# A change to a kernel

A Trainium2 kernel in raw Bass. Each change is traced through the code before it is run; then its result is given, and at the end why.

## The inputs

From the reference program:

~~~python
kernel_name = 'mk_vit_tower_postln_d1_tok_img2048_r4_3fd0f7'
~~~

The reference program's inputs, by name, type and shape:

~~~text
x: float32 [16, 256, 64, 2]
L0_tok_log_dt: float32 [256]
L0_tok_log_w_real: float32 [256, 64]
L0_tok_w_imag: float32 [256, 64]
L0_attn_ln_w: float32 [512]
L0_attn_ln_b: float32 [512]
L0_attn_W_in: float32 [512, 1536]
L0_attn_W_out: float32 [512, 512]
L0_ffn_w1: float32 [2048, 512]
L0_ffn_g1: float32 [512]
L0_ffn_w2: float32 [2048, 512]
L0_ffn_g2: float32 [512]
L0_ffn_w3: float32 [512, 2048]
L0_ffn_g3: float32 [2048]
~~~

## The kernel

This version passes the check below. Parts that the changes do not touch are left out, as marked.

~~~python
from contextlib import ExitStack
import numpy as np
import concourse.bass as bass
from concourse import mybir
F32 = mybir.dt.float32
F16 = mybir.dt.float16
I32 = mybir.dt.int32
ALU = mybir.AluOpType
ACT = mybir.ActivationFunctionType
AX = mybir.AxisListType
P = 128
B, S, D = 16, 256, 512
N = 64
HEADS, DH = 16, 32
HID = 2048
KD = D // P
LB = 8
LA = D // LB
MAGIC = 1.5 * 2.0 ** 23
TWO_PI = 2.0 * np.pi
LN_EPS = 1e-5
def shape_constants():
# ... lines 23 to 41 left out
    rot = DH // 2
# ... lines 43 to 47 left out
    one_hot = np.zeros((HEADS, HEADS, S))
    one_hot[np.arange(HEADS), np.arange(HEADS)] = 1.0
    return {
        "c_mats": mats.astype(np.float32),
        "c_steps": np.broadcast_to(steps, (P, 3, 8)).astype(np.float32).copy(),
# ... lines 53 to 57 left out
class Chain:
    def __init__(self, eng, sem, base=0):
        self.eng, self.sem, self.n, self.base = eng, sem, 0, base
    def did(self, ins):
        ins.then_inc(self.sem, 1)
        self.n += 1
        return self.n
    def link(self, ins):
        self.did(ins)
        self.eng.wait_ge(self.sem, self.base + self.n)
def s4d_phase(nc, ps, X, mats, io):
# ... lines 69 to 71 left out
    with ExitStack() as ctx:
        def sb(name, shape, dt=F32):
            return ctx.enter_context(nc.sbuf_tensor(name, shape, dt))
# ... lines 75 to 83 left out
        O = X[:].rearrange("p c t l -> p (c t l)").rearrange("p (c b g) -> p c b g", c=B, b=LB)
# ... lines 85 to 88 left out
        with ExitStack() as pre:
# ... lines 90 to 107 left out
            with nc.Block() as block:
                @block.sync
                def _(sp):
# ... lines 111 to 114 left out
                    sp.dma_start(lg[:, 0, :], io["L0_tok_log_dt"].rearrange("(o h) -> o h", o=1).broadcast_to([P, S])).then_inc(s_load, 16)
# ... lines 116 to 121 left out
                def _(pe):
                    pe.wait_ge(s_load, 8 * 16)
                    pe.wait_ge(s_dup, 1)
                    for q in range(2):
                        for hb in range(2):
                            src = wdup[:, q, hb].rearrange("p n r -> p (n r)")
                            ins = pe.transpose(ps[:, q, hb * P:(hb + 1) * P], src, mats[:, 0, :])
                    ins.then_inc(s_wT, 1)
                    for c4 in range(4):
                        pe.wait_ge(s_lc, 4 * 16)
                        for hb in range(2):
# ... lines 133 to 135 left out
                            for c in range(4):
                                ins = pe.transpose(ps[:, 2 + j % 4, c * P:(c + 1) * P], craw[:, 4 * c4 + c, hb, :], mats[:, 0, :])
                            ins.then_inc(s_pe, 1)
# ... lines 139 to 177 left out
                def _(dve):
# ... lines 179 to 185 left out
                    L(ts(kf[:], lg[:], 1.4426950408889634, MAGIC, ALU.mult, ALU.add))
                    L(ts(kf[:], kf[:], -MAGIC, None, ALU.add))
# ... lines 188 to 196 left out
                    th, ang, rho, sin_, half, tanh_, turn, cm1, e1, nr, ni, den, g1, g2 = [x[:] for x in sm]
                    L(tt(th, wi[:], dt, ALU.mult))
                    L(ts(turn, th, 1 / TWO_PI, MAGIC, ALU.mult, ALU.add))
                    L(ts(turn, turn, -MAGIC, None, ALU.add))
# ... lines 201 to 215 left out
                    L(stt(out=cm1, in0=half, scalar=-2.0, in1=half, op0=ALU.mult, op1=ALU.mult))
# ... lines 217 to 231 left out
                    for s in range(3):
# ... lines 233 to 235 left out
                        L(ts(km[:], ph[:], cols[:, 0:1], MAGIC, ALU.add, ALU.add))
                        L(stt(out=km[:], in0=km[:], scalar=-MAGIC, in1=ph[:], op0=ALU.add, op1=ALU.subtract))
# ... lines 238 to 251 left out
        with ExitStack() as mn:
# ... lines 253 to 261 left out
            with nc.Block() as block:
# ... lines 263 to 299 left out
                def _(pe):
                    def step(i, k, warm):
# ... lines 302 to 306 left out
                        for h in range(HC):
                            half = slice(LA * (h % 2), LA * (h % 2) + LA)
                            out = ps[half, k, (h // 2) * P:(h // 2) * P + P]
                            pe.matmul(out, rr[:, k, h, :], t1[:, k, h].rearrange("p c b -> p (c b)"), start=True, stop=False, skip_group_check=True)
                            ins = pe.matmul(out, rr[:, k, h, :], t2[:, k, h].rearrange("p c b -> p (c b)"), start=False, stop=True, skip_group_check=True)
                        ins.then_inc(s_mm, 1)
# ... lines 313 to 318 left out
                    for c in range(B):
                        for q in range(2):
# ... lines 321 to 323 left out
                            for b in range(4):
                                ins = pe.transpose(ps[:, bank, b * P:(b + 1) * P], O[:, c, 4 * q + b, :], mats[:, 0, :])
                            ins.then_inc(s_tp, 1)
# ... lines 327 to 346 left out
def attention_weights(nc, ps, io, wi_hi, wi_lo, wo_hi, wo_lo, bias, unq, uno):
    with ExitStack() as ctx:
        def sb(name, shape, dt=F32):
            return ctx.enter_context(nc.sbuf_tensor(name, shape, dt))
        def sem(name):
            return ctx.enter_context(nc.semaphore(name))
        wi = sb("wi_raw", [P, KD, 3 * D])
        wo = sb("wo_raw", [P, KD, D])
        lnw, lnb = sb("lnw", [P, KD]), sb("lnb", [P, KD])
        lnb_b = sb("lnb_b", [P, KD, P])
        rowmax = sb("rowmax", [P, KD])
        rowmax_o = sb("rowmax_o", [P, KD])
        aw = sb("aw", [P, KD])
# ... lines 360 to 364 left out
        sc = sb("w_sc", [P, KD])
# ... lines 366 to 369 left out
        with nc.Block() as block:
# ... lines 371 to 378 left out
            def _(pe):
                pe.wait_ge(w_bias_cols, KD)
                for n in range(3):
                    for k in range(KD):
                        ins = pe.matmul(ps[:, n, :], lnb_b[:, k, :], wi[:, k, n * D:(n + 1) * D], start=(k == 0), stop=(k == KD - 1))
                ins.then_inc(w_bias_done, 1)
# ... lines 385 to 389 left out
            def _(act):
                act.wait_ge(w_scaled, 1)
                for k in range(KD):
# ... lines 393 to 397 left out
            def _(dve):
# ... lines 399 to 402 left out
                for k in range(KD):
# ... lines 404 to 406 left out
                for k in range(KD):
# ... lines 408 to 425 left out
                for k in range(KD):
                    ts(wi[:, k, :], wi[:, k, :], sc[:, k:k + 1], None, ALU.mult).then_inc(w_scaled, 1)
                    ts(wo[:, k, :], wo[:, k, :], s_o, None, ALU.mult).then_inc(w_scaled, 1)
                    dve.wait_ge(w_hi, 2 * k + 1)
                    dve.wait_ge(w_scaled, 2 * k + 2)
                    L(tt(wi_lo[:, k, :], wi[:, k, :], wi_hi[:, k, :], ALU.subtract))
                    dve.wait_ge(w_hi, 2 * k + 2)
                    L(tt(wo_lo[:, k, :], wo[:, k, :], wo_hi[:, k, :], ALU.subtract))
def attention_phase(nc, ps, X, mats, io):
    SCALE = 1.0 / float(np.sqrt(DH))
    ROT = DH // 2
    KM = 96
    with ExitStack() as ctx:
        def sb(name, shape, dt=F32):
            return ctx.enter_context(nc.sbuf_tensor(name, shape, dt))
        def sem(name):
            return ctx.enter_context(nc.semaphore(name))
        wi_hi, wi_lo = sb("wi_hi", [P, KD, 3 * D], F16), sb("wi_lo", [P, KD, 3 * D], F16)
        wo_hi, wo_lo = sb("wo_hi", [P, KD, D], F16), sb("wo_lo", [P, KD, D], F16)
        bias = sb("qkv_bias", [P, 3, D])
        unq, uno = sb("unq", [P, 1]), sb("uno", [P, 1])
        attention_weights(nc, ps, io, wi_hi, wi_lo, wo_hi, wo_lo, bias, unq[:], uno[:])
        rope = sb("rope", [P, 3, 2, ROT // 2])
        ident16 = sb("ident16", [P, P], F16)
        ones = sb("ones", [P, DH])
        half = sb("minus_half", [P, 2])
        xh = sb("xh", [P, 2, D])
        xT_hi, xT_lo = sb("xT_hi", [P, KD, S], F16), sb("xT_lo", [P, KD, S], F16)
        qk = sb("qk", [P, 2, 2, D])
        ro1, ro2 = sb("ro1", [P, 2, 2 * HEADS, ROT // 2, 2]), sb("ro2", [P, 2, 2 * HEADS, ROT // 2, 2])
        V = sb("V", [P, 2, D])
        qs = sb("qs", [P, 2, HEADS, 3, DH], F16)
        ks = sb("ks", [P, 2, HEADS, 3, DH], F16)
        QT, KT = sb("QT", [P, HEADS, S], F16), sb("KT", [P, HEADS, S], F16)
        mneg = sb("mneg", [P, 2, HEADS], F16)
        mrow = sb("mrow", [P, S], F16)
        PT = sb("PT", [P, 4, 2, 2, S])
        rinv = sb("rinv", [P, 2, S])
        cf = sb("cf", [P, 2, S])
        CT_hi, CT_lo = sb("CT_hi", [P, 4, S], F16), sb("CT_lo", [P, 4, S], F16)
        z = sb("z", [P, 2, D])
        st1, mv1, ve1, rs1, rx1 = (sb(n, s) for n, s in (("st1", [P, 2, 6]), ("mv1", [P, 2, 2]), ("ve1", [P, 2]), ("rs1", [P, 2]), ("rx1", [P, 2])))
        st2, mv2, ve2, rs2 = (sb(n, s) for n, s in (("st2", [P, 2, 6]), ("mv2", [P, 2, 2]), ("ve2", [P, 2]), ("rs2", [P, 2])))
        PAIRS = [slice(0, 2), slice(2, 4)]
        RING0, CTX0 = 4, 6
        a_const, a_set = sem("a_const"), sem("a_set")
        ring_full = [sem("ring_full0"), sem("ring_full1")]
        ring_free = [sem("ring_free0"), sem("ring_free1")]
        a_stat, a_pow1, a_rx, a_xh, a_xhi = (sem(n) for n in ("a_stat", "a_pow1", "a_rx", "a_xh", "a_xhi"))
        a_rope, a_hi, a_lo, a_dup = sem("a_rope"), sem("a_hi"), sem("a_lo"), sem("a_dup")
        a_max, a_red, a_mT, a_m1, a_mrow = sem("a_max"), sem("a_red"), sem("a_mT"), sem("a_m1"), sem("a_mrow")
        a_st, a_exp, a_pv, a_inv, a_ctx, a_chi, a_clo = (sem(n) for n in ("a_st", "a_exp", "a_pv", "a_inv", "a_ctx", "a_chi", "a_clo"))
        a_stat2, a_pow2, a_h = sem("a_stat2"), sem("a_pow2"), sem("a_h")
# ... lines 479 to 500 left out
            def of(self, name, t):
                return RING0 + t, t, 0
        def bank16(bank):
            return ps[:, bank, :].bitcast(F16)
        def run(eng, it):
            it(-1, False, True, True, False)
            it(0, True, True, True, False)
            with eng.Fori(1, B - 2) as c:
                it(c, True, True, True, True)
            it(B - 2, True, True, False, True)
            it(B - 1, True, False, False, True)
        with nc.Block() as block:
            @block.sync
            def _(sp):
                sp.dma_start(rope[:], io["c_rope"]).then_inc(a_const, 16)
                sp.dma_start(ident16[:], io["c_ident16"]).then_inc(a_const, 16)
                sp.dma_start(KT[KM:KM + HEADS, :, :], io["c_onehot"]).then_inc(a_const, 16)
            @block.gpsimd
            def _(pool):
                pool.memset(ones[:], 1.0).then_inc(a_set, 1)
                pool.memset(half[:], -0.5).then_inc(a_set, 1)
                pool.wait_ge(a_set, 2)
                pool.wait_ge(a_stat, 5)
                pool.tensor_tensor(rs1[:], ve1[:], half[:], ALU.pow).then_inc(a_pow1, 1)
                def it(c, cur, nxt, nn, prev):
# ... lines 526 to 534 stand in the diff
                    if cur:
                        pool.wait_ge(a_stat2, 5 * (c + 1))
                        pool.tensor_tensor(rs2[:], ve2[:], half[:], ALU.pow).then_inc(a_pow2, 1)
                run(pool, it)
            @block.tensor
            def _(pe):
                pe.wait_ge(a_const, 3 * 16)
                pe.wait_ge(a_set, 2)
                def transpose_x(r, b):
                    for t in range(2):
                        bank, s, n = r.of("X", t)
                        if not (isinstance(n, int) and n == 0):
                            pe.wait_ge(ring_free[s], n)
                        pe.wait_ge(a_xh, 2 * b + t + 1)
                        for k in range(KD):
                            ins = pe.transpose(ps[:, bank, k * P:(k + 1) * P], xh[:, t, k * P:(k + 1) * P], mats[:, 0, :])
                        ins.then_inc(ring_full[s], 1)
                def three(out, lhs, rhs):
                    (ah, al), (bh, bl) = lhs, rhs
                    for k in range(KD):
                        pe.matmul(out, ah(k), bh(k), start=(k == 0), stop=False)
                        pe.matmul(out, ah(k), bl(k), start=False, stop=False)
                    for k in range(KD):
                        ins = pe.matmul(out, al(k), bh(k), start=False, stop=(k == KD - 1))
                    return ins
                def project(r, use, t, n):
                    bank, s, m = r.of(*use)
                    pe.wait_ge(ring_free[s], m)
                    tok, cols = slice(t * P, (t + 1) * P), slice(n * D, (n + 1) * D)
# ... lines 564 to 566 left out
                def it(c, cur, nxt, nn, prev):
                    r = Ring(c, cur, nxt, nn)
                    for j in range(8):
                        if cur:
# ... lines 571 to 575 left out
                            for h in range(4):
                                hh = 4 * (j // 2) + h
                                ins = pe.matmul(ps[:, 2 * (j % 2) + h // 2, (h % 2) * S:(h % 2) * S + S],
                                                QT[0:KM, hh, q0:q0 + P], KT[0:KM, hh, :], start=True, stop=True)
                            ins.then_inc(a_max, 1)
                        if nxt and j % 2:
                            project(r, ("E", j // 2), j // 4, (j // 2) % 2)
                    if cur:
# ... lines 584 to 586 left out
                        mbank = bank16(CTX0 + 1)
                        for t in range(2):
                            ins = pe.transpose(mbank[KM:KM + HEADS, t * P:(t + 1) * P], mneg[:, t, :], ident16[:])
                        ins.then_inc(a_mT, 1)
                        pe.wait_ge(a_mrow, c + 1)
                    def context(g):
# ... lines 593 to 600 left out
                        for part in range(2):
                            for kt in range(2):
                                for h in range(4):
                                    hh = 4 * g + h
                                    lhs = V[:, kt, hh * DH:(hh + 1) * DH] if part == 0 else ones[:]
                                    ins = pe.matmul(ps[32 * h:32 * h + 32, bank, part * S:(part + 1) * S], lhs,
                                                    PT[:, (hh // 2) % 4, hh % 2, kt, :], start=(kt == 0), stop=(kt == 1),
                                                    skip_group_check=True)
                        ins.then_inc(a_pv, 1)
                    if cur:
                        for g in range(4):
                            for pr in range(2):
# ... lines 613 to 615 left out
                                for h in range(2):
                                    for kt in range(2):
                                        hh = 2 * y + h
                                        ins = pe.matmul(ps[:, 2 * pr + h, kt * S:(kt + 1) * S], KT[0:KM + HEADS, hh, kt * P:(kt + 1) * P],
                                                        QT[0:KM + HEADS, hh, :], start=True, stop=True)
                                ins.then_inc(a_st, 1)
                            if g:
                                context(g - 1)
                    def stacks(t):
                        pe.wait_ge(a_lo, 4 * (c + 1) + 2 * t + 2)
                        pe.wait_ge(a_dup, 4 * (c + 1) + 2 * t + 2)
                        for i in range(4):
                            bank, s, m = r.of("T", 4 * t + i)
                            pe.wait_ge(ring_free[s], m)
                            src = qs if i < 2 else ks
                            for h in range(8):
                                hh = 8 * (i % 2) + h
                                ins = pe.transpose(bank16(bank)[0:KM, h * P:(h + 1) * P], src[:, t, hh].rearrange("p s d -> p (s d)"), ident16[:])
                            ins.then_inc(ring_full[s], 1)
# ... lines 635 to 654 left out
            def _(act):
                def x_hi(r, b):
                    for t in range(2):
                        bank, s, n = r.of("X", t)
                        act.wait_ge(ring_full[s], n + 1)
                        act.copy(xT_hi[:, :, t * P:(t + 1) * P], ps[:, bank, :].rearrange("p (k q) -> p k q", k=KD)).then_inc(a_xhi, 1)
                def it(c, cur, nxt, nn, prev):
                    r = Ring(c, cur, nxt, nn)
                    def high(t):
                        act.wait_ge(a_rope, 8 * (c + 1) + 4 * t + 4)
                        act.copy(qs[:, t, :, 0, :], qk[:, t, 0, :].rearrange("p (h d) -> p h d", h=HEADS)).then_inc(a_hi, 1)
                        act.copy(ks[:, t, :, 0, :], qk[:, t, 1, :].rearrange("p (h d) -> p h d", h=HEADS)).then_inc(a_hi, 1)
# ... lines 667 to 677 left out
                    def stacks_out(t):
                        for i in range(4):
# ... lines 680 to 682 left out
                            act.copy(dst[0:KM, 8 * (i % 2):8 * (i % 2) + 8, t * P:(t + 1) * P],
                                     bank16(bank)[0:KM, :].rearrange("p (h q) -> p h q", h=8)).then_inc(ring_free[s], 1)
# ... lines 685 to 691 left out
                        high(1)
                    if cur:
                        ctx_high(0)
                        exps(2)
                        ctx_high(1)
                        exps(3)
                    if nxt:
                        stacks_out(0)
                    if cur:
                        ctx_high(2)
                        ctx_high(3)
                    if nxt:
                        stacks_out(1)
                    if nn:
                        x_hi(r, c + 2)
                x_hi(First(), 0)
                run(act, it)
            @block.vector
            def _(dve):
                tt, ts, stt = dve.tensor_tensor, dve.tensor_scalar, dve.scalar_tensor_tensor
                def normalise(b):
                    n = 5 * b
                    if not isinstance(b, int) or b:
                        dve.wait_ge(a_xh, 2 * b)
# ... lines 716 to 721 stand in the diff
                    ts(ve1[:], mv1[:, :, 1], LN_EPS, None, ALU.add).then_inc(a_stat, 1)
                def normalised(b):
                    dve.wait_ge(a_pow1, b + 1)
                    ts(rx1[:], rs1[:], 256.0, None, ALU.mult).then_inc(a_rx, 1)
                    dve.wait_ge(a_rx, b + 1)
                    for t in range(2):
                        ts(xh[:, t, :], X[:, b, t, :], mv1[:, t, 0:1], rx1[:, t:t + 1], ALU.subtract, ALU.mult).then_inc(a_xh, 1)
                def x_lo(r, b):
                    for t in range(2):
                        bank, s, n = r.of("X", t)
                        dve.wait_ge(a_xhi, 2 * b + 1 + t)
                        tt(xT_lo[:, :, t * P:(t + 1) * P], ps[:, bank, :].rearrange("p (k q) -> p k q", k=KD),
                           xT_hi[:, :, t * P:(t + 1) * P], ALU.subtract).then_inc(ring_free[s], 1)
                def it(c, cur, nxt, nn, prev):
                    r = Ring(c, cur, nxt, nn)
                    def row_max(j):
                        dve.wait_ge(a_max, 8 * c + j + 1)
                        dve.tensor_reduce(mneg[:, j % 2, 4 * (j // 2):4 * (j // 2) + 4],
                                          ps[:, PAIRS[j % 2], :].rearrange("p b (h k) -> p (b h) k", h=2), AX.X, ALU.max,
                                          negate=True).then_inc(a_red, 1)
                    def qk_out(j):
                        bank, s, m = r.of("E", j)
# ... lines 744 to 746 left out
                    def rotate(t):
# ... lines 748 to 751 left out
                        rot = qk[:, t].rearrange("p q (h d) -> p (q h) d", d=DH)[:, :, 0:ROT].rearrange("p h (i e) -> p h i e", e=2)
                        o1, o2 = ro1[:, t], ro2[:, t]
                        def table(k):
                            return rope[:, k, t, :].unsqueeze(1).to_broadcast([P, 2 * HEADS, ROT // 2])
                        tt(o1, rot, table(0).unsqueeze(3).to_broadcast([P, 2 * HEADS, ROT // 2, 2]), ALU.mult).then_inc(a_rope, 1)
# ... lines 757 to 760 left out
                    def low(t):
                        for q, (dst, part) in enumerate(((qs, 1), (ks, 2))):
                            dve.wait_ge(a_hi, 4 * (c + 1) + 2 * t + q + 1)
                            tt(dst[:, t, :, part, :], qk[:, t, q, :].rearrange("p (h d) -> p h d", h=HEADS), dst[:, t, :, 0, :],
# ... lines 765 to 781 left out
                    if cur:
                        dve.wait_ge(a_mT, c + 1)
                        dve.tensor_copy(mrow[KM:KM + HEADS, :], bank16(CTX0 + 1)[KM:KM + HEADS, 0:S]).then_inc(a_m1, 1)
                        dve.wait_ge(a_m1, c + 1)
                        dve.tensor_copy(QT[KM:KM + HEADS, :, :], mrow[KM:KM + HEADS, :].unsqueeze(1).to_broadcast([HEADS, HEADS, S])).then_inc(a_mrow, 1)
                    if nxt:
                        rotate(0)
                        low(0)
                    if cur:
                        context_out(0)
                    if nxt:
                        rotate(1)
                        low(1)
                    if cur:
                        context_out(1)
                        context_low(0)
                    if nn:
                        normalise(c + 2)
                    if cur:
                        context_low(1)
                        context_out(2)
                    if nn:
                        normalised(c + 2)
                    if cur:
                        context_out(3)
                        context_low(2)
                        context_low(3)
                    if nxt:
                        for t in range(2):
                            bank, s, m = r.of("V", t)
                            dve.wait_ge(ring_full[s], m + 1)
                            stt(out=V[:, t, :], in0=ps[:, bank, :], scalar=2.0 ** -16, in1=bias[:, 2, :], op0=ALU.mult, op1=ALU.add).then_inc(ring_free[s], 1)
                    if nn:
                        x_lo(r, c + 2)
                    if cur:
                        n = 5 * c
                        for t in range(2):
                            bank, s, m = r.of("O", t)
                            dve.wait_ge(ring_full[s], m + 1)
                            stt(out=z[:, t, :], in0=ps[:, bank, :], scalar=uno[:, 0:1], in1=X[:, c, t, :], op0=ALU.mult, op1=ALU.add).then_inc(ring_free[s], 1)
                        for t in range(2):
                            bank, s, m = r.of("O", t)
# ... lines 824 to 829 stand in the diff
                        ts(ve2[:], mv2[:, :, 1], LN_EPS / 4, None, ALU.add).then_inc(a_stat2, 1)
                def second_norm(b):
                    dve.wait_ge(a_pow2, b + 1)
                    for t in range(2):
                        ts(X[:, b, t, :], z[:, t, :], mv2[:, t, 0:1], rs2[:, t:t + 1], ALU.subtract, ALU.mult).then_inc(a_h, 1)
                    dve.wait_ge(a_h, 2 * b + 2)
                normalise(0)
                normalised(0)
                x_lo(First(), 0)
                run(dve, it)
                second_norm(B - 1)
def ffn_weight_phase(nc, ps, mats, io, w1T, w2T, w3T, atanh):
    PIECE, PIECES = 1024, HID * D // P // 1024
    HALVINGS = 3
    with ExitStack() as ctx:
        def sb(name, shape, dt=F32):
            return ctx.enter_context(nc.sbuf_tensor(name, shape, dt))
        def sem(name):
            return ctx.enter_context(nc.semaphore(name))
        raw = sb("w_raw", [P, 2, PIECES * PIECE])
        tern = sb("w_tern", [P, PIECES * PIECE], F16)
        ident16 = sb("w_ident16", [P, P], F16)
        ones = sb("w_ones", [P, P])
# ... lines 853 to 860 left out
        def bank16(bank):
            return ps[:, bank, :].bitcast(F16)
        def out_of(w, i):
            if w < 2:
                return (w1T, w2T)[w][:, i % KD, (i // KD) * 1024:(i // KD + 1) * 1024]
            return w3T[:, 2 * i:2 * i + 2, :].rearrange("p k o -> p (k o)")
        with nc.Block() as block:
            @block.sync
            def _(sp):
                sp.dma_start(ident16[:], io["c_ident16"]).then_inc(g_id, 16)
# ... lines 871 to 876 left out
            def _(pool):
                pool.memset(ones[:], 1.0).then_inc(g_ones, 1)
            @block.tensor
            def _(pe):
                pe.wait_ge(g_ones, 1)
                pe.wait_ge(g_id, 16)
                for w in range(3):
                    pe.wait_ge(g_sum, w + 1)
                    pe.matmul(ps[:, 0, w:w + 1], ones[:], rs[:, w:w + 1], start=True, stop=True).then_inc(g_tot, 1)
                    for i in range(8):
                        pe.wait_ge(g_tern, PIECES * w + (PIECES if w == 2 else PIECES // 2 * (i // KD + 1)))
# ... lines 888 to 890 left out
                        for b in range(8):
                            if w < 2:
                                at = (8 * (i // KD) + b) * D + (i % KD) * P
                            else:
                                at = (b % 4) * HID + (2 * i + b // 4) * P
                            ins = pe.transpose(bank16(2 + n % 4)[:, b * P:(b + 1) * P], tern[:, at:at + P], ident16[:])
                        ins.then_inc(g_T, 1)
            @block.scalar
            def _(act):
                for w in range(3):
# ... lines 901 to 904 left out
                    for i in range(1, 8, 2):
                        act.wait_ge(g_T, 8 * w + i + 1)
                        act.copy(out_of(w, i), bank16(2 + i % 4)[:, :]).then_inc(g_Ta, 1)
# ... lines 908 to 911 left out
            def _(dve):
# ... lines 913 to 915 left out
                def total(w):
# ... lines 917 to 920 left out
                    L(ts(mean[:, w:w + 1], ps[:, 0, w:w + 1], 1.0 / (HID * D), None, ALU.mult))
                    L(ts(inv[:, w:w + 1], mean[:, w:w + 1], 1e-8, None, ALU.add))
                    dve.reciprocal(inv[:, w:w + 1], inv[:, w:w + 1]).then_inc(g_inv, 1)
                for w in range(3):
                    total(w)
                    for i in range(PIECES):
# ... lines 927 to 930 left out
                        ts(tern[:, cols], raw[:, w % 2, cols], MAGIC, -MAGIC, ALU.add, ALU.add).then_inc(g_tern, 1)
                    for i in range(0, 8, 2):
                        dve.wait_ge(g_T, 8 * w + i + 1)
                        dve.tensor_copy(out_of(w, i), bank16(2 + i % 4)[:, :]).then_inc(g_Tv, 1)
                s, = (mean[:],)
                for r in range(HALVINGS):
                    L(tt(a[0][:], s, s, ALU.mult))
                    L(ts(a[0][:], a[0][:], -1.0, 1.0, ALU.mult, ALU.add))
                    dve.tensor_scalar(a[0][:], a[0][:], 1e-30, None, ALU.max).then_inc(g_half, 1)
                    dve.wait_ge(g_sqrt, r + 1)
                    L(dve.reciprocal(a[2][:], a[1][:]))
                    L(tt(a[2][:], a[2][:], a[0][:], ALU.mult))
                    L(tt(a[1][:], a[1][:], a[2][:], ALU.add))
                    L(ts(a[1][:], a[1][:], 0.5, 1.0, ALU.mult, ALU.add))
                    L(dve.reciprocal(a[1][:], a[1][:]))
                    L(tt(s, s, a[1][:], ALU.mult))
                L(tt(a[3][:], s, s, ALU.mult))
                L(ts(a[4][:], a[3][:], 1.0 / 15, None, ALU.mult))
                for k in (13, 11, 9, 7, 5, 3):
                    L(stt(out=a[4][:], in0=a[4][:], scalar=1.0 / k, in1=a[3][:], op0=ALU.add, op1=ALU.mult))
# ... lines 951 to 956 stand in the diff
    with ExitStack() as ctx:
        def sb(name, shape, dt=F32):
            return ctx.enter_context(nc.sbuf_tensor(name, shape, dt))
        def sem(name):
            return ctx.enter_context(nc.semaphore(name))
        g12 = sb("g12", [P, 2, D])
        g3 = sb("g3", [P, HID])
        at127 = sb("at127", [P, 3])
        half = sb("f_halfb", [P, 1])
# ... lines 966 to 979 stand in the diff
        ssum, msq, rms = sb("f_ssum", [P, 1]), sb("f_msq", [P, 1]), sb("f_rms", [P, 1])
        top, topr = sb("f_top", [P, 2]), sb("f_topr", [P, 2])
        s12 = sb("f_s12", [P, 2])
        d12 = sb("f_d12", [P, 2, 2])
        ss3, am3 = sb("f_ss3", [P, CHUNKS]), sb("f_am3b", [P, CHUNKS])
        t3 = [sb(f"f_t3{i}", [P, 1]) for i in range(8)]
        rms3 = sb("f_rms3", [P, 1])
        s3 = sb("f_s3b", [P, 1])
        d3 = sb("f_d3b", [P, 2])
        st, mv, ve, rz = sb("f_stb", [P, 6]), sb("f_mv", [P, 2]), sb("f_ve", [P, 1]), sb("f_rz", [P, 1])
        names = ("f_const f_set f_half f_u f_am f_ssq f_pow f_sc f_q f_qT f_qTo f_a f_b f_silu f_v f_sq f_u3 f_am3 f_s3 f_pow3 "
                 "f_q3 f_q3T f_q3oa f_q3ov f_y f_z f_st f_powz f_h f_out").split()
        K = {n: sem(n + "_s") for n in names}
        SC, S3, ST = 5, 10, 3
        def bank16(bank):
            return ps[:, bank, :].bitcast(F16)
        def run(eng, tile):
            tile(0, 0, False, True, True, False)
            tile(0, 1, True, True, True, False)
            with eng.Fori(1, B - 1) as c:
                tile(c, 0, True, True, True, True)
                tile(c, 1, True, True, True, True)
            tile(B - 1, 0, True, False, True, True)
            tile(B - 1, 1, True, False, False, True)
        def before(c, t):
            return (c, 0) if t else (c - 1, 1)
        with nc.Block() as block:
            @block.sync
            def _(sp):
                sp.dma_start(ident16[:], io["c_ident16"]).then_inc(K["f_const"], 16)
                for i, name in enumerate(("L0_ffn_g1", "L0_ffn_g2")):
                    sp.dma_start(g12[:, i, :], io[name].rearrange("(o d) -> o d", o=1).broadcast_to([P, D])).then_inc(K["f_const"], 16)
                sp.dma_start(g3[:], io["L0_ffn_g3"].rearrange("(o d) -> o d", o=1).broadcast_to([P, HID])).then_inc(K["f_const"], 16)
                def store(c):
                    sp.wait_ge(K["f_h"], 2 * (c + 1))
# ... lines 1015 to 1019 left out
            def _(pool):
                pool.memset(half[:], -0.5).then_inc(K["f_half"], 1)
# ... lines 1022 to 1024 left out
                    if not first:
                        pool.wait_ge(K["f_q"], 2 * T)
                    for i in range(2):
                        pool.tensor_tensor(u[:, i, :], X[:, c, t, :], g12[:, i, :], ALU.mult).then_inc(K["f_u"], 1)
                def power_front(T):
                    pool.wait_ge(K["f_sc"], SC * T + 1)
                    pool.tensor_tensor(rms[:], msq[:], half[:], ALU.pow).then_inc(K["f_pow"], 1)
                def tile(c, t, back, front, ahead, both):
                    T = 2 * c + t
                    for j in range(CHUNKS):
                        pool.wait_ge(K["f_v"], CHUNKS * T + j + 1)
                        cols = slice(512 * j, 512 * j + 512)
                        pool.tensor_tensor(u3[:, cols], v[:, cols], g3[:, cols], ALU.mult).then_inc(K["f_u3"], 1)
                    if front:
                        gains(c + 1, t, T + 2, False)
                    pool.wait_ge(K["f_s3"], S3 * T + 4)
                    pool.tensor_tensor(rms3[:], t3[2][:], half[:], ALU.pow).then_inc(K["f_pow3"], 1)
                    if front:
                        power_front(T + 2)
                    if back:
                        power_last(T - 1)
                def power_last(T):
                    pool.wait_ge(K["f_st"], ST * T + 3)
                    pool.tensor_tensor(rz[:], ve[:], half[:], ALU.pow).then_inc(K["f_powz"], 1)
                for T in range(2):
                    gains(0, T, T, T == 0)
                    power_front(T)
                run(pool, tile)
                power_last(2 * B - 1)
            @block.tensor
            def _(pe):
                pe.wait_ge(K["f_const"], 4 * 16)
                def inputs(T, first):
                    pe.wait_ge(K["f_q"], 2 * T + 2)
                    if not first:
# ... lines 1060 to 1066 stand in the diff
                    for b in range(2):
                        if not (isinstance(T, int) and T == 0):
# ... lines 1069 to 1075 stand in the diff
                        pe.wait_ge(K["f_z"], T)
                    for k in range(HID // P):
                        if k % 8 == 0:
                            pe.wait_ge(K[("f_q3oa", "f_q3ov")[k // 8]], T + 1)
                        ins = pe.matmul(ps[:, 6, :], q3T[:, k, :], w3T[:, k, :], start=(k == 0), stop=(k == HID // P - 1))
                    ins.then_inc(K["f_y"], 1)
                def tile(c, t, back, front, ahead, both):
                    T = 2 * c + t
                    pe.wait_ge(K["f_qTo"], T + 1)
                    for j in range(CHUNKS):
                        for i, (wT, full, free) in enumerate(((w1T, "f_a", "f_silu"), (w2T, "f_b", "f_v"))):
                            if not (isinstance(T, int) and T == 0 and j < 2):
                                pe.wait_ge(K[free], CHUNKS * T + j - 1)
                            for k in range(KD):
                                ins = pe.matmul(ps[:, 2 * i + j % 2, :], qT[:, i, k, :], wT[:, k, 512 * j:512 * j + 512],
                                                start=(k == 0), stop=(k == KD - 1))
                            ins.then_inc(K[full], 1)
                    def fill():
                        if ahead:
# ... lines 1095 to 1104 left out
            def _(act):
                act.wait_ge(K["f_set"], 3)
# ... lines 1107 to 1110 left out
                def quantise(T):
                    act.wait_ge(K["f_sc"], SC * T + 4)
                    for i in range(2):
                        act.activation(q[:, i, :], u[:, i, :], ACT.Identity, scale=s12[:, i:i + 1], bias=off[:, 0:1]).then_inc(K["f_q"], 1)
                def inputs_out(T):
                    act.wait_ge(K["f_qT"], T + 1)
                    act.activation(qT[:].rearrange("p i k q -> p (i k q)"), bank16(7)[:, :], ACT.Identity, bias=off[:, 1:2]).then_inc(K["f_qTo"], 1)
                def q3_out(T):
                    act.wait_ge(K["f_q3T"], 2 * T + 2)
                    act.activation(q3T[:, 0:8, :].rearrange("p k q -> p (k q)"), bank16(4)[:, :], ACT.Identity, bias=off[:, 1:2]).then_inc(K["f_q3oa"], 1)
# ... lines 1121 to 1125 left out
                def tile(c, t, back, front, ahead, both):
# ... lines 1127 to 1144 left out
                    act.wait_ge(K["f_s3"], S3 * T + 9)
                    act.activation(q3[:], u3[:], ACT.Identity, scale=s3[:], bias=off[:, 0:1]).then_inc(K["f_q3"], 1)
# ... lines 1147 to 1158 left out
            def _(dve):
                tt, ts, stt = dve.tensor_tensor, dve.tensor_scalar, dve.scalar_tensor_tensor
                ts(at127[:], atanh, 1.0 / 127, None, ALU.mult).then_inc(K["f_set"], 1)
                def front_a(c, t, T):
# ... lines 1163 to 1165 left out
                    ts(msq[:], ssum[:], 1.0 / D, RMS_EPS, ALU.mult, ALU.add).then_inc(K["f_sc"], 1)
                def front_b(c, t, T):
                    n = SC * T
                    dve.wait_ge(K["f_am"], T + 1)
                    dve.wait_ge(K["f_pow"], T + 1)
                    ts(top[:], amax[:], rms[:], 1e-4, ALU.mult, ALU.max).then_inc(K["f_sc"], 1)
                    dve.wait_ge(K["f_sc"], n + 2)
                    dve.reciprocal(topr[:], top[:]).then_inc(K["f_sc"], 1)
                    dve.wait_ge(K["f_sc"], n + 3)
                    ts(s12[:], topr[:], rms[:], 127.0, ALU.mult, ALU.mult).then_inc(K["f_sc"], 1)
                    tt(d12[:, t, :], top[:], at127[:, 0:2], ALU.mult).then_inc(K["f_sc"], 1)
                def largest(T, j):
                    dve.wait_ge(K["f_u3"], CHUNKS * T + j + 1)
                    dve.tensor_reduce(am3[:, j:j + 1], u3[:, 512 * j:512 * j + 512], AX.X, ALU.max, apply_absolute_value=True).then_inc(K["f_am3"], 1)
                def finish(c, t, T):
                    dve.wait_ge(K["f_powz"], T + 1)
                    ts(X[:, c, t, :], z[:], mv[:, 0:1], rz[:], ALU.subtract, ALU.mult).then_inc(K["f_h"], 1)
                    dve.wait_ge(K["f_h"], T + 1)
                def residual(c, t, T):
                    n = ST * T
                    dve.wait_ge(K["f_y"], T + 1)
# ... lines 1187 to 1192 stand in the diff
                    ts(ve[:], mv[:, 1:2], LN_EPS, None, ALU.add).then_inc(K["f_st"], 1)
                def q3_out(T):
                    dve.wait_ge(K["f_q3T"], 2 * T + 2)
                    ts(q3T[:, 8:16, :].rearrange("p k q -> p (k q)"), bank16(5)[:, :], -OFFSET, None, ALU.add).then_inc(K["f_q3ov"], 1)
                def tile(c, t, back, front, ahead, both):
                    T = 2 * c + t
                    cb, tb = before(c, t)
                    def value(j):
                        dve.wait_ge(K["f_silu"], CHUNKS * T + j + 1)
                        dve.wait_ge(K["f_b"], CHUNKS * T + j + 1)
                        tt(v[:, 512 * j:512 * j + 512], ps[:, 2 + j % 2, :], gate[:, j % 2, :], ALU.mult).then_inc(K["f_v"], 1)
                    if back:
                        dve.wait_ge(K["f_q3"], T)
                    value(0)
                    if back and not (isinstance(T, int) and T < 2):
                        cc, tc = before(cb, tb)
                        finish(cc, tc, T - 2)
                    value(1)
                    largest(T, 0)
                    value(2)
                    largest(T, 1)
                    value(3)
# ... lines 1215 to 1218 left out
                    n = S3 * T
                    x = [a[:] for a in t3]
                    def step(k, ins, wait=True):
                        ins.then_inc(K["f_s3"], 1)
                        if wait:
                            dve.wait_ge(K["f_s3"], n + k)
                    dve.wait_ge(K["f_sq"], CHUNKS * T + 4)
                    step(1, dve.tensor_reduce(x[0], ss3[:], AX.X, ALU.add))
                    d2 = d12[:, t, 1:2]
                    step(2, ts(x[1], x[0], d2, 1.0 / HID, ALU.mult, ALU.mult))
                    dve.wait_ge(K["f_am3"], CHUNKS * T + 4)
                    step(3, dve.tensor_reduce(x[3], am3[:], AX.X, ALU.max))
                    step(4, ts(x[2], x[1], d2, RMS_EPS, ALU.mult, ALU.add))
                    if front:
                        front_a(c + 1, t, T + 2)
                    dve.wait_ge(K["f_pow3"], T + 1)
                    step(5, tt(x[4], rms3[:], d2, ALU.mult))
                    step(6, tt(x[5], x[4], x[3], ALU.mult))
                    step(7, ts(x[6], x[5], 1e-4, None, ALU.max))
                    step(8, dve.reciprocal(x[7], x[6]))
                    step(9, ts(s3[:], x[7], x[4], 127.0, ALU.mult, ALU.mult), False)
                    step(10, tt(d3[:, t:t + 1], x[6], at127[:, 2:3], ALU.mult))
                    if front:
# ... lines 1242 to 1248 stand in the diff
                    front_a(0, T, T)
                    front_b(0, T, T)
                run(dve, tile)
                finish(B - 1, 0, 2 * B - 2)
                q3_out(2 * B - 1)
                residual(B - 1, 1, 2 * B - 1)
                finish(B - 1, 1, 2 * B - 1)
def program(nc, io, out):
    with ExitStack() as ctx:
        X = ctx.enter_context(nc.sbuf_tensor("X", [P, B, 2, D], F32))
        mats = ctx.enter_context(nc.sbuf_tensor("mats", [P, 5, P], F32))
        ps = ctx.enter_context(nc.psum_tensor("ps", [P, 8, 512], F32))
        s4d_phase(nc, ps, X, mats, io)
        attention_phase(nc, ps, X, mats, io)
        w1T = ctx.enter_context(nc.sbuf_tensor("w1T", [P, KD, HID], F16))
        w2T = ctx.enter_context(nc.sbuf_tensor("w2T", [P, KD, HID], F16))
        w3T = ctx.enter_context(nc.sbuf_tensor("w3T", [P, HID // P, D], F16))
        atanh = ctx.enter_context(nc.sbuf_tensor("atanh", [P, 3], F32))
# ... lines 1267 to 1270 left out
def kernel(**inputs):
# ... lines 1272 to 1277 left out
    out = nc.dram_tensor("out", (B, S, D), F32, kind="ExternalOutput").ap()
# ... lines 1279 to 1281 left out
~~~

## The check

Each version is built for the chip and then run in the instruction-level simulator with its race detector on. The run must end, and the outputs must be finite and agree with the reference within bounds. A version can fail by a data race, a semaphore race, a deadlock, NaN or inf, wrong values, a read of memory that it has not written, or a refusal by the build. The simulator fills memory that was never written with NaN and refuses most reads of bytes that still belong to an earlier tile.

## Change 1, to the kernel above

~~~diff
--- before.py
+++ after.py
@@ -526,9 +526,9 @@
                     if nxt:
                         for t in range(2):
                             pool.wait_ge(a_hi, 4 * (c + 1) + 2 * t + 1)
-                            pool.tensor_copy(qs[:, t, :, 2, :], qs[:, t, :, 0, :]).then_inc(a_dup, 1)
+                            pool.tensor_tensor(qs[:, t, :, 2, :], qs[:, t, :, 0, :], qs[:, t, :, 0, :], ALU.max).then_inc(a_dup, 1)
                             pool.wait_ge(a_hi, 4 * (c + 1) + 2 * t + 2)
-                            pool.tensor_copy(ks[:, t, :, 1, :], ks[:, t, :, 0, :]).then_inc(a_dup, 1)
+                            pool.tensor_tensor(ks[:, t, :, 1, :], ks[:, t, :, 0, :], ks[:, t, :, 0, :], ALU.max).then_inc(a_dup, 1)
                     if nn:
                         pool.wait_ge(a_stat, 5 * (c + 3))
                         pool.tensor_tensor(rs1[:], ve1[:], half[:], ALU.pow).then_inc(a_pow1, 1)
@@ -716,6 +716,7 @@
                     for t in range(2):
                         dve.bn_stats(st1[:, t, :], X[:, b, t, :]).then_inc(a_stat, 1)
                     for t in range(2):
+                        dve.wait_ge(a_set, 2)
                         dve.wait_ge(a_stat, n + 1 + t)
                         dve.bn_aggr(mv1[:, t, :], st1[:, t, :]).then_inc(a_stat, 1)
                     dve.wait_ge(a_stat, n + 4)
@@ -824,6 +825,7 @@
                             dve.wait_ge(ring_free[s], m + 1)
                             dve.bn_stats(st2[:, t, :], z[:, t, :]).then_inc(a_stat2, 1)
                         for t in range(2):
+                            dve.wait_ge(a_set, 2)
                             dve.wait_ge(a_stat2, n + 1 + t)
                             dve.bn_aggr(mv2[:, t, :], st2[:, t, :]).then_inc(a_stat2, 1)
                         dve.wait_ge(a_stat2, n + 4)
@@ -951,6 +953,7 @@
                 L(stt(out=atanh, in0=a[4][:], scalar=1.0, in1=s, op0=ALU.add, op1=ALU.mult))
                 L(ts(atanh, atanh, 2.0 ** HALVINGS, None, ALU.mult))
 def ffn_phase(nc, ps, X, io, w1T, w2T, w3T, atanh, out):
+    ROUND = MAGIC + 0x6600
     OFFSET = 1536.0
     RMS_EPS = 1e-8
     CHUNKS = HID // 512
@@ -966,14 +969,15 @@
         off = sb("f_off", [P, 2])
         ident16 = sb("f_ident16", [P, P], F16)
         u = sb("f_u", [P, 2, D])
-        q = sb("f_qq", [P, 2, D], F16)
+        q = sb("f_qq", [P, 2, D])
         qT = sb("f_qT", [P, 2, KD, P], F16)
         sqx = sb("f_sqx", [P, D])
         sq = sb("f_sqo", [P, 2, 512])
         gate = sb("f_gate", [P, 2, 512])
         v = sb("f_vv", [P, HID])
         u3 = sb("f_u3b", [P, HID])
-        q3 = sb("f_q3b", [P, HID], F16)
+        q3 = sb("f_q3b", [P, HID])
+        low, low3 = q[:].bitcast(F16).rearrange("p i (d w) -> p i d w", w=2)[:, :, :, 0], q3[:].bitcast(F16).rearrange("p (d w) -> p d w", w=2)[:, :, 0]
         q3T = sb("f_q3Tb", [P, HID // P, P], F16)
         z = sb("f_zb", [P, D])
         amax = sb("f_amaxb", [P, 2])
@@ -1060,7 +1064,7 @@
                         pe.wait_ge(K["f_qTo"], T)
                     for i in range(2):
                         for k in range(KD):
-                            ins = pe.transpose(bank16(7)[:, (KD * i + k) * P:(KD * i + k + 1) * P], q[:, i, k * P:(k + 1) * P], ident16[:])
+                            ins = pe.transpose(bank16(7)[:, (KD * i + k) * P:(KD * i + k + 1) * P], low[:, i, k * P:(k + 1) * P], ident16[:])
                     ins.then_inc(K["f_qT"], 1)
                 def last_product(T, c, t, fill):
                     pe.wait_ge(K["f_q3"], T + 1)
@@ -1069,7 +1073,7 @@
                             pe.wait_ge(K[("f_q3oa", "f_q3ov")[b]], T)
                         for k in range(8):
                             kk = 8 * b + k
-                            ins = pe.transpose(bank16(4 + b)[:, k * P:(k + 1) * P], q3[:, kk * P:(kk + 1) * P], ident16[:])
+                            ins = pe.transpose(bank16(4 + b)[:, k * P:(k + 1) * P], low3[:, kk * P:(kk + 1) * P], ident16[:])
                         ins.then_inc(K["f_q3T"], 1)
                     fill()
                     if not (isinstance(T, int) and T == 0):
@@ -1187,6 +1191,7 @@
                     stt(out=z[:], in0=ps[:, 6, :], scalar=d3[:, t:t + 1], in1=X[:, c, t, :], op0=ALU.mult, op1=ALU.add).then_inc(K["f_z"], 1)
                     dve.wait_ge(K["f_z"], T + 1)
                     dve.bn_stats(st[:], z[:]).then_inc(K["f_st"], 1)
+                    dve.wait_ge(K["f_set"], 3)
                     dve.wait_ge(K["f_st"], n + 1)
                     dve.bn_aggr(mv[:], st[:]).then_inc(K["f_st"], 1)
                     dve.wait_ge(K["f_st"], n + 2)
@@ -1242,7 +1247,7 @@
                         front_b(c + 1, t, T + 2)
                     if back:
                         residual(cb, tb, T - 1)
-                dve.memset(off[:, 0:1], OFFSET).then_inc(K["f_set"], 1)
+                dve.memset(off[:, 0:1], ROUND).then_inc(K["f_set"], 1)
                 dve.memset(off[:, 1:2], -OFFSET).then_inc(K["f_set"], 1)
                 dve.wait_ge(K["f_set"], 3)
                 for T in range(2):
~~~

### Trace

1. The diff, hunk by hunk.
   - Attention, Pool: the copies into `qs[..., 2, :]` and `ks[..., 1, :]` become `tensor_tensor` max of the source with itself. Same buffers, same `a_dup` increments.
   - Attention, Vector: `dve.wait_ge(a_set, 2)` is added before each `bn_aggr` in `normalise` and in the `z` statistics.
   - FFN: `ROUND = MAGIC + 0x6600` is new.
   - `q` and `q3` go from F16 to F32. `low` and `low3` are F16 views of their even half-words.
   - The transposes into banks 7, 4 and 5 read `low` and `low3`.
   - `residual` gains `dve.wait_ge(K["f_set"], 3)`.
   - `off[:, 0:1]` becomes `ROUND` instead of `OFFSET`.

2. Does max(a, a) deliver the same half-precision value? Both inputs are the slice that `act.copy(qs[:, t, :, 0, :], ...)` wrote, and `a_hi` is waited at `4*(c+1) + 2*t + 1`. For c = -1, t = 0 that is 1; `ks` waits for 2; t = 1 waits for 3 and 4. A middle trip c = 7 gives 33 to 36, and c = 14 gives 61 to 64. The output is slot 2 or slot 1, disjoint from slot 0. An F16 value passes through fp32 unchanged and max returns it. All operands are SBUF, so Pool may touch them. The count stays 4 per sample, so `stacks` waiting for `4*(c+1) + 2*t + 2` on `a_dup` is met as before.

3. Does that Pool op read anything from another Q7 core's partitions? Each element is read and written on its own partition, and the source comes from ScalarE behind a semaphore. The port time-multiplexing of two inputs costs time only.

4. Can the `a_set` wait block or be met by the wrong increments? Pool issues `pool.memset(ones[:], 1.0).then_inc(a_set, 1)` and the `half` memset, with no wait ahead of either. The value reaches 2 and no printed line clears it or adds to it. Both increments must land for 2, so only one total can satisfy the wait. Pool afterwards waits for `a_stat` 5 from Vector, but its memsets come before that wait, so there is no cycle. For b = 0, 2 and 15 the added wait behaves alike: 2 is a constant threshold on a value that stays at 2. The neighbouring waits `a_stat >= n + 1 + t` remain, so `bn_aggr` still follows its `bn_stats`.

5. Does the `f_set` wait in `residual` close a cycle on Vector's own queue? Vector increments it for `at127`, then for each `off` memset: three in all. The body already executes `dve.wait_ge(K["f_set"], 3)` before `for T in range(2)` and before `run(dve, tile)`. `residual` is first called within `run`, at the tile for T = 1 with T - 1 = 0. By then the value is 3 and stays 3 through T = 31. The wait is redundant.

6. Who reads `off[:, 0:1]`? Printed users are `quantise` and the `q3` activation, both to the F32 buffers now. ScalarE begins with `act.wait_ge(K["f_set"], 3)`, so the new constant is there. The `-OFFSET` column and the immediate `-OFFSET` in `q3_out` are unchanged. Some ScalarE lines are left out (1107 to 1110, 1127 to 1144); nothing printed puts that column elsewhere.

7. What do the bits hold? MAGIC = 12582912, whose fp32 pattern is 0x4B400000, with one unit per integer between 2^23 and 2^24. 0x6600 = 26112, so ROUND = 12609024, exact in fp32 and below 16777216, with pattern 0x4B406600. The activation gives `u * s12 + ROUND`, rounded to an integer, so the pattern is 0x4B406600 + k. For k = 127 the low half is 0x667F; for k = -127 it is 0x6581; neither carries out of 16 bits.

8. Is that low half 1536 + k in F16? 0x6600 has exponent field 25 and mantissa 512: 2^10 * 1.5 = 1536. One step in [1024, 2048) is 1, so 0x667F is 1663 and 0x6581 is 1409. Subtracting 1536 gives 127 and -127. The offset 26112 is even, so ties go to even k, as they did around 1536. The range is bounded: `top` is at least `amax * rms` and `s12` is 127 * rms / top, so |k| stays at about 127; even 128 would fit. The same holds for `s3` with `x[6]`. The Trainium skill's ScalarE page describes scale and bias as one fused multiply-add with a single rounding, and gives identity a 1 ULP budget as a stop criterion. A slip of one unit would be one quantisation step. An exact linear cubic leaves none, and the full-range identity result is the value itself.

9. Do the views pick the right half? `q[:]` is [128, 2, 512] F32; bitcast gives [128, 2, 1024] F16, split to (d = 512, w = 2), index w = 0, which leaves [128, 2, 512] with step 2. Byte offsets are 4d: the low half in little-endian order. `low3` is [128, 2048] with step 2 from [128, 4096]. For k = 3, i = 1 the slice is columns 384 to 511 of row 1. For kk = 15 it is 1920 to 2047, in bounds.

10. Are these operands legal for TensorE? Starts are multiples of 4 bytes, dtype F16 matches `ident16` and the F16 bank view. Step 2 lies along the free dimension and partitions come from dim 0. Outputs are unchanged unit-step 128-element runs, even and word-aligned, so the paired 2-byte transpose write still lands each element in its place. Bank 7 receives 8 * 128 F16 = 2048 bytes, one bank.

11. Is anything read unwritten or raced? ScalarE writes all four bytes of each word of `q` before `f_q` reaches `2*T + 2`: 2 at T = 0, 64 at T = 31. PE waits for that value. For `q3`, one activation writes all 2048 words and PE waits for `f_q3 >= T + 1`. The strided reads cover a subset of those bytes. Semaphore positions around both buffers are untouched by the diff, so reuse stays guarded by the same waits; the skipped ScalarE lines that hold some of them are not in the diff.

12. Space: growth is 2048 + 4096 = 6144 bytes per partition. X 65536, mats 2560, three weight buffers 49152, and the FFN's printed large buffers 63744 make about 181000, against roughly 212992 usable. There is ample room.

13. Weighing: the riskiest new access is PE's read of the low half-words of `q3`. It is closed by `pe.wait_ge(K["f_q3"], T + 1)` and by the arithmetic 0x6600 + k = F16 of 1536 + k. The waits added meet constants that are always reached, and the Pool ops keep their values. The residual doubt lies in how the build treats the stepped view. The forecast is a pass.

Verdict before the run: it passes the check (chance of passing: 91 in 100).

### Result

The version was refused by the build.

~~~text
AssertionError: tensor_tensor on nc.gpsimd: max with in0 dt.float16, in1 dt.float16 and out dt.float16 has no Pool-engine datapath: with a floating-point out the Pool engine runs only pow, or add, subtract and mult on floating-point inputs (neuron-cc: NCC_IBIR766 "the Pool engine only supports pow/add/subtract/mult for float TensorTensor", or NCC_IXCG966 / NCC_IXCG083 when in0 is a 32- or 64-bit integer); use nc.vector.tensor_tensor
  line 518, in attention_phase: @block.gpsimd
  line 538, in _: run(pool, it)
  line 506, in run: it(-1, False, True, True, False)
  line 529, in it: pool.tensor_tensor(qs[:, t, :, 2, :], qs[:, t, :, 0, :], qs[:, t, :, 0, :], ALU.max).then_inc(a_dup, 1)
~~~

## Trying a fix

The build refuses `tensor_tensor` `max` with float16 inputs and output on Pool: with a floating-point output that engine's `tensor_tensor` takes only pow, add, subtract and mult. Line 529 names the changed `qs` copy, reached through `run` at `it(-1, False, True, True, False)`, where `nxt` is true. Steps 2 and 3 checked the value of max and the partitions, but not whether Pool has the operation. The changed `ks` line has the same slip and would be refused next. A repair has to deliver the unchanged F16 half in slot 2 or slot 1 with one `a_dup` increment each. `tensor_copy` on Pool does this with one input, and the kernel built with it before. Moving max to Vector would alter its queue for nothing. The other printed Pool `tensor_tensor` calls use pow or mult.

~~~diff
--- before.py
+++ after.py
@@ -527,7 +527,7 @@
                         for t in range(2):
                             pool.wait_ge(a_hi, 4 * (c + 1) + 2 * t + 1)
-                            pool.tensor_tensor(qs[:, t, :, 2, :], qs[:, t, :, 0, :], qs[:, t, :, 0, :], ALU.max).then_inc(a_dup, 1)
+                            pool.tensor_copy(qs[:, t, :, 2, :], qs[:, t, :, 0, :]).then_inc(a_dup, 1)
                             pool.wait_ge(a_hi, 4 * (c + 1) + 2 * t + 2)
-                            pool.tensor_tensor(ks[:, t, :, 1, :], ks[:, t, :, 0, :], ks[:, t, :, 0, :], ALU.max).then_inc(a_dup, 1)
+                            pool.tensor_copy(ks[:, t, :, 1, :], ks[:, t, :, 0, :]).then_inc(a_dup, 1)
                     if nn:
                         pool.wait_ge(a_stat, 5 * (c + 3))
~~~

Both refused calls are gone, and `a_dup` still rises by 4 per sample. What remains is what the early refusal hid: the F32 `q` and `q3`, `ROUND`, and the stepped F16 views read by the transposes. The pattern 0x4B406600 + k carries the F16 value 1536 + k in its low half, the growth of 6144 bytes should fit, and the added waits meet constant counts. The build's treatment of the step of 2 is the main doubt; a pass is expected. Chance of passing: 88 in 100.

The patched version passed the check.

The run confirms that `tensor_copy` is accepted for both duplicates and that the remaining hunks pass together, though none was tested alone and the patched version was not run on a chip. The patch cures the fault and adds no order. It gives up the change's Pool `tensor_tensor` form at the `qs` and `ks` lines. The forecast's "Both refused calls" is loose with the message: the build stopped at the `qs` call and never reached the `ks` one.

## Why change 1 failed

The rule comes from the build's message: whether Pool runs a `tensor_tensor` depends on the operation together with the dtypes, and `max` with a floating-point output is outside the permitted set. `qs` and `ks` are both declared `F16`. Before the change these lines were protected because `pool.tensor_copy` is no `tensor_tensor` and carries no ALU operation. The refusal comes while the program is traced, before any value, wait or race is examined.

On a chip. The build refuses this version, so no program exists and nothing reaches a chip.

The trace in hindsight. Step 2 went wrong, and step 3 stayed beside the same fault. Step 2 checked the values, the semaphore counts and the memory: "All operands are SBUF, so Pool may touch them." Access to the memory does not show that the engine has the operation for that dtype. Every printed Pool `tensor_tensor` before the change uses `ALU.pow` or `ALU.mult`, which made `max` the new operation to question.

Step 12 holds on a recount: `g12`, `g3`, `u`, `q`, `qT`, `sqx`, `sq`, `gate`, `v`, `u3`, `q3`, `q3T` and `z` give 63488 bytes, `ident16` adds 256 for 63744, and 65536 + 2560 + 49152 + 63744 is 180992. Step 13 put the residual doubt on the stepped view, which the patched version keeps and which passed; the refusal came from the Pool operation.

To carry over. When a change gives a Pool `tensor_tensor` a new ALU operation, check the operation together with the input and output dtypes against what that engine runs; with a floating-point output, `max` is refused while `mult` on float inputs is allowed.
